# A change to a kernel

A Trainium2 kernel in raw Bass. Each change is traced through the code before it is run; then its result is given, and at the end why.

## The inputs

The reference program's inputs, by name, type and shape:

~~~text
x: float32 [8, 256, 256]
ctx_1024: float32 [8, 256, 256]
mask_BxS2_ff1: float32 [8, 256]
g_xattn: float32 [2]
g_ffn: float32 [2]
L0_ffn_Wg: float32 [256, 16]
L0_ffn_bg: float32 [16]
L0_ffn_W1: float32 [16, 256, 1024]
L0_ffn_b1: float32 [16, 1024]
L0_ffn_W2: float32 [16, 1024, 256]
L0_ffn_b2: float32 [16, 256]
L1_xattn_wq: float32 [256, 256]
L1_xattn_wk: float32 [256, 256]
L1_xattn_wv: float32 [256, 256]
L1_xattn_ln_gamma: float32 [256]
L1_xattn_ln_beta: float32 [256]
L1_xattn_dense_w: float32 [256, 256]
L1_xattn_dense_b: float32 [256]
L1_ffn_rn_g: float32 [256]
L1_ffn_rn_b: float32 [256]
L1_ffn_router_w: float32 [8, 256]
L1_ffn_router_b: float32 [8]
L1_ffn_ln_g: float32 [8, 256]
L1_ffn_ln_b: float32 [8, 256]
L1_ffn_w1: float32 [8, 256, 1024]
L1_ffn_b1: float32 [8, 1024]
L1_ffn_w2: float32 [8, 1024, 256]
L1_ffn_b2: float32 [8, 256]
~~~

## The kernel

This version passes the check below. Parts that the changes do not touch are left out, as marked.

~~~python
from contextlib import ExitStack
import numpy as np
import concourse.bass as bass
from concourse import mybir
F32, BF16, I32 = mybir.dt.float32, mybir.dt.bfloat16, mybir.dt.int32
ACT = mybir.ActivationFunctionType
ALU = mybir.AluOpType
AX = mybir.AxisListType
P = 128
B, S, D = 8, 256, 256
NT = B * S // P
H, DH = 16, 16
HU = 8
NU = 2 * B
# ... lines 15 to 20 left out
    def __init__(self, c, reg=None):
        self.c, self.reg = c, reg
# ... lines 23 to 32 left out
    def turn(self, m, a):
        k = a * (self.c // m + 1)
        return k if self.reg is None else self.reg * (a * (4 // m)) + k
# ... lines 36 to 42 left out
def wait(e, sem, value):
    if not isinstance(value, int):
        e.wait_ge(sem, value)
        if e.engine in TICKS:
# ... lines 47 to 57 stand in the diff
    with e.Fori(0, LOOPS, 1) as i:
        for j in range(4):
            step(Unit(LOOP_FROM + j, i))
    for n in range(LOOP_FROM + 4 * LOOPS, last + 1):
# ... lines 62 to 68 stand in the diff
        ps = lambda n, s, d: ctx.enter_context(nc.psum_tensor(n, s, d))
        sem = top
        stats, mv, vare, mhalf, rstd, nmr = K["ln"]
# ... lines 72 to 90 left out
        S1 = [ps(f"S1{i}", [P, 2, S], F32) for i in range(2)]
        S2 = [ps(f"S2{i}", [P, 2, 2, S], F32) for i in range(2)]
        O = ps("O", [P, 512], F32)
        M = ps("M", [P, 512], F32)
# ... lines 95 to 99 left out
        s_st, s_rs, s_dv = sem("s_st"), sem("s_rs"), sem("s_dv")
# ... lines 101 to 104 left out
        s_m = [sem(f"s_m{i}") for i in range(4)]
# ... lines 106 to 119 stand in the diff
            load(x_sb, x, 0, s_x)
            load(ctx_sb, ctx_in, 0, s_cx)
            e.dma_start(gates[:, 0:2], g_x.rearrange("(a n) -> a n", a=1).to_broadcast([P, 2])).then_inc(s_g, 16)
            e.dma_start(gates[:, 4:6], g_f.rearrange("(a n) -> a n", a=1).to_broadcast([P, 2])).then_inc(s_g, 16)
# ... lines 124 to 127 left out
            def step(n):
                if n.reg is None and n.c == 0:
                    load(ctx_sb, ctx_in, 3, s_cx)
                    for i in range(2, len(GROUPS)):
                        load(x_sb, x, i, s_x)
# ... lines 133 to 138 stand in the diff
                    e.dma_start(q6[KR:KM, m.mod(4), :, :],
# ... lines 140 to 160 left out
            over_units(e, step, -2, NU)
# ... lines 162 to 169 stand in the diff
                ins.then_inc(s_cst, 1)
                e.wait_ge(s_cst, c[0])
            e.memset(mhalf[:], -0.5).then_inc(s_cst, 1)
            e.memset(x_sb[:, NT:, :], 0.0).then_inc(s_cst, 1)
# ... lines 174 to 205 left out
            def step(n):
# ... lines 207 to 238 left out
                if n.valid():
                    r = n.mod(4)
                    wait(e, s_pv, (n - 4).times(2, 3))
                    e.tensor_copy(v32[:, r, :, :, 0:DH],
                                  ctx_sb[:, bass.ds(n.tile(), 2), P * n.mod(2):P * n.mod(2) + P].rearrange(
# ... lines 244 to 249 stand in the diff
            e.memset(K["tri"][:], 1.0).then_inc(s_zr, 1)
            e.memset(K["onesf"][:], 1.0).then_inc(s_zr, 1)
            e.wait_ge(s_zr, 4)
# ... lines 253 to 261 stand in the diff
                    t = n.tile() + c
                    e.activation(qn[:, n.mod(2), c:c + 1, :], x_sb[:, bass.ds(t, 1), P * n.mod(2):P * n.mod(2) + P],
                                 ACT.Identity, bias=nmr[:, bass.ds(t, 1)], scale=rstd[:, bass.ds(t, 1)]).then_inc(s_qn, 1)
# ... lines 265 to 274 left out
            def step(n):
                m, u = n - 2, n + 2
                first = n.reg is None and n.c < 0
                if first:
                    if n.c == -1:
                        e.wait_ge(s_nm, 2)
# ... lines 281 to 286 stand in the diff
                    wait(e, s_tt, u.times(1, 1))
                    if u.reg is not None or u.c >= 2:
# ... lines 289 to 314 left out
            e.wait_ge(s_nm, 1)
            e.wait_ge(s_cst, 5)
            normalise(Unit(0))
            e.wait_ge(s_g, 32)
# ... lines 319 to 327 stand in the diff
                e.scalar_tensor_tensor(nmr[:, sl], mv[:, sl, 0], -1.0, rstd[:, sl], ALU.mult, ALU.mult).then_inc(s_nm, 1)
# ... lines 329 to 355 left out
            def heads(n, a, b):
                for h in range(a, b):
# ... lines 358 to 360 left out
                    e.tensor_reduce(nm[:, n.mod(2), h, :], S1[h % 2][:], axis=AX.X, op=ALU.max, negate=True
                                    ).then_inc(s_mx, 1)
            def step(n):
# ... lines 364 to 369 stand in the diff
                    wait(e, s_p1, u.times(1, 1))
# ... lines 371 to 381 left out
                if n.reg is None and n.c <= 1:
# ... lines 383 to 396 stand in the diff
                wait(e, s_cu, u.times(1, 1))
                wait(e, s_mte, (u - 4).times(1, 1))
# ... lines 399 to 452 left out
            def step(n):
# ... lines 454 to 457 left out
                for u in range(4):
# ... lines 459 to 471 left out
                    if project is not None and n.c >= 0 and u // 2 < project[1] - project[0]:
# ... lines 473 to 475 left out
                        else:
                            lin.multiply(e, t, product)
                    if u == 1 and (m - 1).valid():
# ... lines 479 to 490 stand in the diff
    def __call__(self, ins):
        ins.then_inc(self.sem, 1)
        self.count += 1
        self.e.wait_ge(self.sem, self.count)
FF = 1024
NJ = FF // P
E0, CAP = 16, P
E1 = 8
TOK = B * S
# ... lines 500 to 502 left out
def clear_rows(e, table, K):
    for i in range(table.shape[0] // 1024):
# ... lines 505 to 573 stand in the diff
    c(e.tensor_tensor(w, lg, mx.unsqueeze(2).to_broadcast(sh), ALU.is_equal))
    c(e.tensor_tensor(w, w, iw, ALU.mult))
    c(e.tensor_reduce(wm, w, axis=AX.X, op=ALU.max))
    c(e.tensor_tensor(oh, w, wm.unsqueeze(2).to_broadcast(sh), ALU.is_equal))
def keep_clock(e, bank, K, n):
    for _ in range(n):
        e.matmul(bank, K["onesb"][:], K["onesb"][:, 0:1].to_broadcast([P, bank.shape[1]]), start=True, stop=True)
# ... lines 581 to 588 left out
class Head:
    def __init__(self, sync, tensor, scalar, vector, pool, stored, gates=None):
        self.sync, self.tensor, self.scalar, self.vector, self.pool = sync, tensor, scalar, vector, pool
# ... lines 592 to 599 stand in the diff
    GR, YR = 8, 4
    AHEAD = GR - 2
    with ExitStack() as ctx:
        sb = lambda n, s, d: ctx.enter_context(nc.sbuf_tensor(pre + n, s, d))
        rows = sb("rows", [P, GR, D], F32)
# ... lines 605 to 609 left out
        HP, Y, T = banks
        turned, product = [t[:, 0:D] for t in T], [HP[1][:, 4 * i:4 * i + 4, :].rearrange("p a b -> p (a b)") for i in range(2)]
# ... lines 612 to 614 left out
        s_st = [sem(f"{pre}st{i}") for i in range(YR)]
        s_t, s_te, s_hp, s_h, s_d, s_y = (sem(pre + n) for n in ("t", "te", "hp", "h", "d", "y"))
# ... lines 617 to 750 left out
def top2_tiles(nc, sem, K, table, cols, load, load_small, out, s_gt, head, banks):
    w1, w2, s_w1, s_w2, ready = K["w1"], K["w2"], K["s_w1"], K["s_w2"], K["w_ready"]
    WR, tiles = len(s_w1), SLOTS
    GR, YR = 8, 4
    AHEAD = GR - 2
    with ExitStack() as ctx:
        sb = lambda n, s: ctx.enter_context(nc.sbuf_tensor("e1_" + n, s, F32))
        rows = sb("rows", [P, GR, D])
# ... lines 759 to 764 left out
        HP, Y, T = banks
# ... lines 766 to 770 left out
        s_t, s_te, s_hp, s_h, s_d, s_b, s_y, s_z = (sem("e1_" + n) for n in ("t", "te", "hp", "h", "d", "b", "y", "z"))
# ... lines 772 to 915 left out
# ... lines 916 to 925 stand in the diff
# ... lines 926 to 942 left out
def list_table(c, e, table, lists, n, f, ii, s_tab):
    used, part, tile = (lists[:, n * i:n * i + n] for i in range(3))
    c(e.tensor_copy(f[:, 0, :], part))
    c(e.scalar_tensor_tensor(f[:, 0, :], tile, float(P), f[:, 0, :], ALU.mult, ALU.add))
    c(e.tensor_copy(ii, f[:, 0, :]))
# ... lines 948 to 970 stand in the diff
            ohp = sb2("ohp", [P, NT, P], BF16)
            rhs = sb2("rhs", [P, NT, 3, E0], BF16)
# ... lines 973 to 1008 stand in the diff
                e.wait_ge(K["s_zero"], K["n_zero"])
                e.wait_ge(s_tab, 1)
# ... lines 1011 to 1038 stand in the diff
                e.wait_ge(s_b1, 3)
                prefix_counts(e, Cv, oh, E0, K["tri"], K["onesb"]).then_inc(s_cn, 1)
                lin.project(e, IN_ROUTING, IN_GAP, turned, products)
                e.wait_ge(s_rt, 1)
# ... lines 1043 to 1054 stand in the diff
                lin.keep_product(e, copy, IN_FIRST, products, lin.value)
                lin.keep_turned(e, copy, IN_ROUTING, turned)
                lin.keep_turned(e, copy, IN_ROUTING + 1, turned)
                e.wait_ge(s_io, 4)
                e.wait_ge(s_rt, 1)
                list_scaled(e, rhs, part, None, s_sd)
# ... lines 1061 to 1078 stand in the diff
                e.wait_ge(s_cn, 1)
                c(e.tensor_tensor(w[:], Cv, oh[:], ALU.mult))
# ... lines 1081 to 1086 stand in the diff
                c(e.reciprocal(g, se))
                c(e.scalar_tensor_tensor(gk[:], g, gates[:, 6:7], keep, ALU.mult, ALU.mult))
                e.wait_ge(s_cn, 2)
                list_table(c, e, table, L[:, 256:256 + 3 * E0], E0, lf, li[:], s_tab)
            def load(e, n, second, dst, s, free):
                free()
                load_w0(e, a, n, second, dst, s)
# ... lines 1094 to 1098 left out
def load_w0(e, a, n, second, dst, s):
    if second:
        src = a["L0_ffn_W2"].rearrange("e (j p) d -> p (e j) d", p=P)[:, bass.ds(n.times(NJ), NJ), :]
    else:
        src = a["L0_ffn_W1"].rearrange("e (k p) f -> p (e k) f", p=P)[:, bass.ds(n.times(2), 2), :]
    e.dma_start(dst, src).then_inc(s, 16)
EPS_K, EPS_LN = 1e-6, 1e-6
HW = P + HU
ROWS = NT + 4
class KeysValues:
# ... lines 1109 to 1114 stand in the diff
        self.db = sb("c_db", [1, D], F32)
        self.crow = sb("c_row", [ROWS, P], F32)
        self.ccol = sb("c_col", [P, ROWS], F32)
# ... lines 1118 to 1120 left out
        self.s_kt, self.s_ke, self.s_kp, self.s_kr, self.s_kc = (sem("kv_" + n) for n in ("kt", "ke", "kp", "kr", "kc"))
        self.s_kg, self.s_cm, self.s_cw, self.s_kb, self.s_ks, self.s_kf, self.s_kz, self.s_kd = (
            sem("kv_" + n) for n in ("kg", "cm", "cw", "kb", "ks", "kf", "kz", "kd"))
# ... lines 1124 to 1130 stand in the diff
# ... lines 1131 to 1142 left out
    def load(self, e):
# ... lines 1144 to 1149 left out
        e.dma_start(self.bet[:], row("ln_beta").to_broadcast([P, D])).then_inc(s, 16)
        e.dma_start(self.db[:], row("dense_b")).then_inc(s, 16)
        e.dma_start(self.crow[0:NT, :], a["mask_BxS2_ff1"].rearrange("b (c p) -> (b c) p", p=P)).then_inc(s, 16)
        e.dma_start(self.crow[NT:NT + 2, :], a["L1_xattn_ln_gamma"].rearrange("(k p) -> k p", p=P)).then_inc(s, 16)
# ... lines 1154 to 1160 stand in the diff
        self.mean, self.eps = sb("mean", [P, 6]), sb("eps", [P, 1])
# ... lines 1162 to 1166 left out
    def turn(self, e, t, turned, arrived=None):
        e.wait_ge(self.s_ke, t)
        if arrived is not None:
            for i, (t0, t1) in enumerate(GROUPS):
                if t0 <= t < t1:
                    e.wait_ge(arrived[i], 16)
        for k in range(2):
            i = e.transpose(turned[t % 2][:, P * k:P * k + P], self.K["ctx"][:, t, P * k:P * k + P], self.K["identf"][:])
        i.then_inc(self.s_kt, 1)
    def multiply(self, e, t, product):
        e.wait_ge(self.s_wkv, 32)
        e.wait_ge(self.s_ke, t + 1)
        wait(e, self.s_kr, t - 1)
        for k in range(2):
            i = e.matmul(product[t % 2], self.ctxT[:, t % 2, k, :], self.wkv[:, k, :], start=(k == 0), stop=(k == 1))
        i.then_inc(self.s_kp, 1)
    def project(self, e, first, end, turned, product, arrived=None):
        self.turn(e, first, turned, arrived)
        for t in range(first, end):
            if t + 1 < end:
                self.turn(e, t + 1, turned, arrived)
            self.multiply(e, t, product)
    def keep_turned(self, e, copy, t, turned):
        e.wait_ge(self.s_kt, t + 1)
        wait(e, self.s_kp, t - 1)
        copy(self.ctxT[:, t % 2].rearrange("p k t -> p (k t)"), turned[t % 2]).then_inc(self.s_ke, 1)
    def keep_product(self, e, copy, t, product, value):
        e.wait_ge(self.s_kp, t + 1)
        copy(self.key[:, t, :], product[t % 2][:, 0:D])
        copy(value(t), product[t % 2][:, D:2 * D]).then_inc(self.s_kr, 1)
# ... lines 1197 to 1202 left out
    def keep_scalar(self, e, first, end, turned, product, value):
        self.keep(e, lambda o, i: e.activation(o, i, ACT.Copy), first, end, turned, product, value)
# ... lines 1205 to 1221 left out
    def scalar(self, e, t):
        e.wait_ge(self.s_kb, 4 * t + 4)
        wait(e, self.s_kf, 5 * (t - 1))
        e.activation(self.rs[:, t % 2, :], self.mv[:, t % 2, :, 1], ACT.Sqrt, bias=self.eps[:]).then_inc(self.s_ks, 1)
# ... lines 1226 to 1266 left out
    def vector(self, e, n, means):
        if n == 1:
            self.centre(e, means)
        if n + LEAD < NT:
            self.moments(e, n + LEAD)
        if n + LEAD - 1 < NT:
            self.complete(e, n + LEAD - 1)
    def pool(self, e, n):
        if n == 0:
            e.wait_ge(self.s_kr, NT)
            e.memset(self.values[:, :, 0:1], 1.0)
            e.memset(self.values[:, :, VW - 1:VW], 1.0)
        if n < NT:
            t = n
            em = self.ccol[:, t:t + 1]
            e.wait_ge(self.s_kz, t + 1)
            e.wait_ge(self.s_kf, 5 * t + 5)
            e.tensor_scalar(self.key[:, t, :], self.key[:, t, :], em, None, ALU.mult)
            e.tensor_scalar(self.value(t), self.tk[:, t % 2, D:2 * D], em, None, ALU.mult).then_inc(self.s_kd, 1)
EPS_K, EPS_LN = 1e-6, 1e-6
HW = P + HU
ROWS = NT + 4
# ... lines 1289 to 1295 left out
def linear_attention(nc, sem, a, K, out):
    x_sb, gates, lin = K["x"], K["gates"], K["lin"]
    wq, wd, db, gam, bet = lin.wq, lin.wd, lin.db, lin.gam, lin.bet
    with ExitStack() as ctx:
        sb = lambda n, s, d=F32: ctx.enter_context(nc.sbuf_tensor("c_" + n, s, d))
        ps = lambda n: ctx.enter_context(nc.psum_tensor("c_" + n, [P, 512], F32))
# ... lines 1302 to 1305 left out
        xT = sb("xT", [P, 2, 2, P])
# ... lines 1307 to 1316 left out
        eps = sb("eps", [P, 3])
# ... lines 1318 to 1323 left out
        flat = nc.dram_tensor("c_flat", [B, H, S, DH], F32, kind="Internal").ap()
# ... lines 1325 to 1332 left out
        s_ds, s_rz, s_zi, s_zz, s_zt, s_ze, s_lg, s_lge = (
            sem("c_" + n) for n in ("ds", "rz", "zi", "zz", "zt", "ze", "lg", "lge"))
# ... lines 1335 to 1345 left out
        with nc.Block() as block:
            @block.sync
            def _(e):
# ... lines 1349 to 1357 left out
                for b in range(B):
# ... lines 1359 to 1363 left out
                    for t in (2 * b, 2 * b + 1):
                        wait(e, s_ot, t - 3)
# ... lines 1366 to 1373 stand in the diff
                c(e.memset(headm[:], 1.0))
                c(e.affine_select(out=headm[:], in_=headm[:], compare_op=ALU.is_ge, fill=0.0, base=0,
                                  pattern=[[-DH, HU]], channel_multiplier=1))
                c(e.affine_select(out=headm[:], in_=headm[:], compare_op=ALU.is_ge, fill=0.0, base=DH - 1,
                                  pattern=[[DH, HU]], channel_multiplier=-1))
# ... lines 1379 to 1407 left out
                        e.tensor_copy(top["par"][:, :, dst:dst + n], colT[:, r0:r0 + n * E1].rearrange("p (e n) -> p e n", n=n))
# ... lines 1409 to 1490 left out
                def logits(t):
                    e.wait_ge(s_ze, t + 1)
                    for k in range(2):
                        i = e.matmul(LG[:, t, :], zT[:, t % 4, k, :], wr[:, k, :], start=(k == 0), stop=(k == 1))
                    i.then_inc(s_lg, 1)
# ... lines 1496 to 1539 left out
                def root(t):
                    e.wait_ge(s_vq, t + 1)
                    e.activation(rs[:, t % 2], rs[:, t % 2], ACT.Sqrt, bias=eps[:, 0:1]).then_inc(s_sq, 1)
# ... lines 1543 to 1645 left out
                def normalise(t):
                    e.wait_ge(s_rz, t + 1)
                    e.reciprocal(rd[:, t], rd[:, t]).then_inc(s_zi, 1)
                    e.wait_ge(s_zi, t + 1)
                    e.tensor_scalar(z[:, t, :], x_sb[:, t, :], mvd[:, t, 0:1], rd[:, t], ALU.subtract, ALU.mult).then_inc(s_zz, 1)
# ... lines 1651 to 1683 left out
                e.tensor_tensor(top["lg"][:], LG, rbw[:].unsqueeze(1).to_broadcast([P, NT, E1]), ALU.add).then_inc(s_lge, 1)
                e.wait_ge(s_lge, 1)
def top2_layer(nc, sem, a, K, out):
    x_sb, gates = K["x"], K["gates"]
    par, lg = K["top"]["par"], K["top"]["lg"]
    with ExitStack() as ctx:
        sb = lambda n, s, d=F32: ctx.enter_context(nc.sbuf_tensor("d_" + n, s, d))
# ... lines 1691 to 1693 left out
        s_rt, s_et = sem("d_rt"), sem("d_et")
        s_od, s_gc, s_gt = sem("d_od"), sem("d_gc"), sem("d_gt")
        s_sd = [sem("d_scaled_act"), sem("d_scaled_pool")]
        def entry(e, n, k, top):
            return e.value_load(etab[0:1, k, bass.ds(n.times(1), 1)], min_val=0, max_val=top)
        def load(e, n, second, dst, s, free):
            x, new = entry(e, n, 0, E1 - 1), entry(e, n, 1, 1)
            if second:
                src = a["L1_ffn_w2"].rearrange("e (j p) d -> p (e j) d", p=P)[:, bass.ds(x * NJ, NJ), :]
            else:
                src = a["L1_ffn_w1"].rearrange("e (k p) f -> p (e k) f", p=P)[:, bass.ds(x * 2, 2), :]
            free()
            e.dma_start(dst, src, **({} if n.reg is None and n.c < 2 else {"cond": new})).then_inc(s, 16)
# ... lines 1707 to 1710 left out
        with ExitStack() as c2:
# ... lines 1712 to 1735 left out
            C, F = (v[:, 0:4, :].rearrange("p a b -> p (a b)") for v in HP)
# ... lines 1737 to 1847 left out
    ctx = ExitStack()
    K["w1"] = ctx.enter_context(nc.sbuf_tensor(pre + "up", [P, tiles, 2, FF], F32))
    K["w2"] = ctx.enter_context(nc.sbuf_tensor(pre + "down", [P, tiles, NJ, D], F32))
    K["s_w1"] = [sem(f"{pre}up{i}") for i in range(tiles)]
    K["s_w2"] = [sem(f"{pre}down{i}") for i in range(tiles)]
    K["w_ready"] = 0
    return ctx
class Phase:
    def __init__(self, nc):
        self.nc, self.held = nc, []
    def __call__(self, name):
        self.held.append(self.nc.alloc_semaphore(name))
        return self.held[-1]
    def __enter__(self):
        return self
    def __exit__(self, *error):
        if error[0] is None:
            self.nc.clear_and_free_semaphores(self.held)
            self.nc.all_engine_barrier()
def program(nc, a, out):
    with ExitStack() as ctx:
        sb = lambda n, s, d: ctx.enter_context(nc.sbuf_tensor(n, s, d))
        sem = lambda n: ctx.enter_context(nc.semaphore(n))
        K = {"x": sb("x_sb", [P, NT + 2, D], F32), "ctx": sb("ctx_sb", [P, NT + 2, D], F32),
             "gates": sb("gates", [P, 8], F32)}
        for q in (mybir.EngineType.Pool, mybir.EngineType.SP):
            TICKS[q] = ctx.enter_context(nc.semaphore(f"tick_{len(TICKS)}"))
        K["identf"] = sb("identf", [P, P], F32)
# ... lines 1876 to 1878 left out
        K["ln"] = (sb("stats", [P, NT, 6], F32), sb("mv", [P, NT, 2], F32), sb("vare", [P, NT], F32),
                   sb("mhalf", [P, NT], F32), sb("rstd", [P, NT + 2], F32),
                   sb("nmr", [P, NT + 2], F32))
        K["gk0"] = sb("gk0", [P, NT], F32)
        K["rows"] = nc.dram_tensor("rows", [TOK, D], F32, kind="Internal").ap()
# ... lines 1884 to 1888 left out
        tmp = (sb("stats2", [P, NT, 6], F32), sb("mv2", [P, NT, 2], F32), sb("vare2", [P, NT], F32), K["ln"][3],
# ... lines 1890 to 1896 stand in the diff
        with expert_weights(nc, sem, "w0_", K, 4):
# ... lines 1898 to 1906 stand in the diff
# ... lines 1907 to 1922 left out
~~~

## The check

Each version is built for the chip and then run in the instruction-level simulator with its race detector on. The run must end, and the outputs must be finite and agree with the reference within bounds. A version can fail by a data race, a semaphore race, a deadlock, NaN or inf, wrong values, a read of memory that it has not written, or a refusal by the build. The simulator fills memory that was never written with NaN and refuses most reads of bytes that still belong to an earlier tile.

## Change 1, to the kernel above

~~~diff
--- before.py
+++ after.py
@@ -47,11 +47,14 @@
             e.sem_inc(TICKS[e.engine], 1)
     elif value > 0:
         e.wait_ge(sem, value)
-LOOP_FROM, LOOPS = 3, 3
+LOOP_FROM, LOOPS = 3, 2
 GROUPS = ((0, 2), (2, 4), (4, 8), (8, 12), (12, 16))
 STATISTICS_AT = {-2: 1, 0: 2, 1: 3, 2: 4}
 PROJECT_AT = {-2: (0, 2), -1: (2, 7), 0: (7, 9), 1: (9, 10)}
 IN_START, IN_FIRST, IN_ROUTING, IN_GAP = 10, 11, 12, 14
+GT = 4
+MEASURE_AT, ROOT_AT = {13: 0, 14: 1, 15: 2}, {14: 0, 15: 1, 16: 2}
+EARLY = 3 * GT
 def over_units(e, step, first=-2, last=NU + 2):
     for n in range(first, LOOP_FROM):
         step(Unit(n))
@@ -62,7 +65,7 @@
         step(Unit(n))
 def attention(nc, top, a, K):
     x_sb, ctx_sb, gates, identf = K["x"], K["ctx"], K["gates"], K["identf"]
-    next_dve, next_pool, _, _ = K["ln_b"]
+    rows_ln, route = K["ln_b"], K["route"]
     x, ctx_in, g_x, g_f = a["x"], a["ctx_1024"], a["g_xattn"], a["g_ffn"]
     with ExitStack() as ctx:
         sb = lambda n, s, d: ctx.enter_context(nc.sbuf_tensor("a_" + n, s, d))
@@ -106,14 +109,13 @@
         s_s1, s_mx, s_mp, s_mt, s_mte = sem("s_s1"), sem("s_mx"), sem("s_mp"), sem("s_mt"), sem("s_mte")
         s_s2, s_e, s_pv, s_oe, s_ot, s_n = (sem(n) for n in ("s_s2", "s_e", "s_pv", "s_oe", "s_ot", "s_n"))
         s_xw, s_zr, s_nm = sem("s_xw"), sem("s_zr"), sem("s_nm")
-        block = ctx.enter_context(nc.Block())
         lin = K["lin"]
         turned = [O[:, 0:S], S2[1][:, 1].rearrange("p c t -> p (c t)")[:, 0:S]]
         product = [S2[0][:, i].rearrange("p c t -> p (c t)") for i in range(2)]
-        turned_end = [S2[i][:, 0].rearrange("p c t -> p (c t)")[:, 0:S] for i in range(2)]
-        product_end = [v[:].rearrange("p c t -> p (c t)") for v in S1]
-        @block.sync
-        def _(e):
+        xT_turned = [v[:].rearrange("p c t -> p (c t)").rearrange("p (a b t) -> p a b t", a=2, b=2) for v in S1]
+        logits = M[:, 0:NT * E0].rearrange("p (t e) -> p t e", e=E0)
+        route.place_banks(xT_turned, logits)
+        def sync(e):
             def load(dst, src, i, s):
                 t0, t1 = GROUPS[i]
                 e.dma_start(dst[:, t0:t1, :], src.rearrange("b (c p) d -> p (b c) d", p=P)[:, t0:t1, :]).then_inc(s[i], 16)
@@ -133,6 +135,8 @@
                     load(ctx_sb, ctx_in, 4, s_cx)
                 if n.reg is None and n.c == 2:
                     lin.load(e)
+                if n.reg is None and n.c == 13:
+                    route.load(e, a)
                 m = n - 1
                 if m.valid():
                     wait(e, s_mte, m.times(1, 1))
@@ -162,8 +166,7 @@
             e.wait_ge(s_q6[NU % 4], 96 * (NU // 4 + 1))
             e.wait_ge(s_zr, 1)
             clear_rows(e, K["y0"], K)
-        @block.gpsimd
-        def _(e):
+        def pool(e):
             c = [0]
             def cst(ins):
                 c[0] += 1
@@ -244,6 +247,8 @@
                                       "p c (h d) -> p c h d", d=DH)).then_inc(s_v, 1)
                 if n.reg is None and n.c in STATISTICS_AT:
                     rsqrt(STATISTICS_AT[n.c])
+                if n.reg is None and n.c in ROOT_AT:
+                    rows_ln.root(e, ROOT_AT[n.c])
             over_units(e, step, -2, NU)
             e.memset(K["zeros"][:], 0.0).then_inc(s_zr, 1)
             e.memset(K["onesb"][:], 1.0).then_inc(s_zr, 1)
@@ -253,9 +258,8 @@
             e.affine_select(out=K["tri"][:], in_=K["tri"][:], compare_op=ALU.is_gt, fill=0.0, base=0,
                             pattern=[[1, P]], channel_multiplier=-1).then_inc(s_zr, 1)
             e.wait_ge(s_zr, 5)
-            next_pool(e)
-        @block.scalar
-        def _(e):
+            rows_ln.root(e, 3)
+        def scalar(e):
             def normalise(n):
                 wait(e, s_tt, (n - 2).times(1, 1))
                 for c in range(2):
@@ -281,6 +285,8 @@
                     normalise(n + 3)
                 if m.valid():
                     exps(m, 0)
+                if n.reg is None and n.c == NU + 2:
+                    route.keep_turned_scalar(e, 4)
                 if (m - 1).valid():
                     evac(m - 1, 1)
                 if u.prepared():
@@ -319,9 +325,8 @@
             e.activation(gates[:, 2:4], gates[:, 0:2], ACT.Tanh).then_inc(s_tg, 1)
             e.activation(gates[:, 6:8], gates[:, 4:6], ACT.Tanh).then_inc(s_tg, 1)
             over_units(e, step)
-            lin.keep_scalar(e, IN_START, IN_FIRST, turned_end, product_end, lin.staged)
-        @block.vector
-        def _(e):
+            route.keep_turned_scalar(e, 5)
+        def vector(e):
             def shift(g):
                 sl = slice(*GROUPS[g])
                 e.wait_ge(s_rs, g + 1)
@@ -364,6 +369,8 @@
                 m, u = n - 2, n + 2
                 if (m - 1).valid():
                     norm(m - 1, 0)
+                if n.reg is None and n.c == NU + 1:
+                    route.keep_turned_vector(e, 1)
                 if n.valid():
                     heads(n, 0, 3)
                 if u.prepared():
@@ -383,14 +390,27 @@
                     e.memset(k6[KR:KM, n.c + 2].rearrange("p h t -> p (h t)").bitcast(F32), BF16_ONES).then_inc(s_ones, 1)
                 if n.reg is None and n.c == 2:
                     e.wait_ge(s_tg, 2)
-                if n.reg is None and 15 <= n.c <= 17:
-                    e.wait_ge(s_xw, 4 * (n.c - 3))
-                    next_dve(e, n.c - 15, n.c - 15)
+                if n.reg is None and n.c == NU - 1:
+                    rows_ln.shift(e, 0)
+                    route.normalise(e, 0, GT)
+                if n.reg is None and n.c in MEASURE_AT:
+                    g = MEASURE_AT[n.c]
+                    e.wait_ge(s_xw, 4 * 4 * (g + 1))
+                    rows_ln.variances(e, g)
+                if n.reg is None and n.c == NU:
+                    route.keep_turned_vector(e, 0)
+                    rows_ln.shift(e, 1)
+                    route.normalise(e, GT, 2 * GT)
+                    rows_ln.shift(e, 2)
+                    route.normalise(e, 2 * GT, EARLY)
+                if n.reg is None and n.c == NU + 1:
+                    route.keep_turned_vector(e, 2)
+                    route.keep_turned_vector(e, 3)
             over_units(e, step)
             e.wait_ge(s_xw, 4 * NU)
-            next_dve(e, 3, 3)
-        @block.tensor
-        def _(e):
+            rows_ln.variances(e, 3)
+            rows_ln.shift(e, 3)
+        def tensor(e):
             e.wait_ge(s_cst, 18)
             def split_transposes(u):
                 wait(e, s_qn, u.times(2, 2))
@@ -479,12 +499,25 @@
                         out_transposes(m - 1, 1)
                     if u == 2 and m.valid():
                         values(m, 0)
+                    if n.reg is None and n.c >= NU:
+                        router(n.c - NU, u)
                     if u == 3 and m.valid():
                         out_transposes(m, 0)
+            def router(step, u):
+                if step == 0 and u == 1:
+                    e.wait_ge(s_mx, HU * NU)
+                    route.turn(e, 0)
+                if step == 0 and u == 3:
+                    route.turn(e, 1)
+                if step == 1:
+                    route.turn(e, 2 + u)
+                if step == 1 and u == 2:
+                    e.wait_ge(s_mte, NU)
+                    route.multiply(e, 0)
+                if step == 1 and u == 3:
+                    route.multiply(e, 1)
             over_units(e, step)
-            e.wait_ge(s_e, 4 * NU)
-            e.wait_ge(s_mx, HU * NU)
-            lin.project(e, IN_START, IN_FIRST, turned_end, product_end)
+        return Head(sync, tensor, scalar, vector, pool, None)
 class Chain:
     def __init__(self, e, sem, count=0):
         self.e, self.sem, self.count = e, sem, count
@@ -505,69 +538,90 @@
         e.dma_start(table[i * 1024:(i + 1) * 1024, :].rearrange("(p c) d -> p c d", p=P),
                     K["zeros"][:].unsqueeze(1).to_broadcast([P, 8, D])).then_inc(K["s_zero"], 16)
         K["n_zero"] += 16
-GT = 4
-def layer_norm_rows(sem, name, x_sb, tmp, twice=False, eps=1e-5, before=None):
-    stats, mv, vare, mhalf, rstd, nmr = tmp
-    s_st, s_var, s_rs, s_nm, s_out = (sem(name + n) for n in ("_stats", "_var", "_rstd", "_nmr", "_out"))
-    groups, powers = NT // GT, 2 if twice else 1
-    order = [(g, 0) for g in range(groups)] if not twice else (
-        [(0, 0)] + [v for g in range(1, groups) for v in ((g, 0), (g - 1, 1))] + [(groups - 1, 1)])
-    cols = lambda g: slice(GT * g, GT * g + GT)
-    done = [0]
-    def dve(e, first=0, last=groups + powers - 1):
-        def measure(g):
-            tiles = range(GT * g, GT * g + GT)
-            if before is not None:
-                for t in tiles:
-                    ready = before(e, t)
-                e.wait_ge(*ready)
-            for t in tiles:
-                e.bn_stats(stats[:, t, :], x_sb[:, t, :]).then_inc(s_st, 1)
-            done[0] += GT
-            e.wait_ge(s_st, done[0])
-            for t in tiles:
-                e.bn_aggr(mv[:, t, :], stats[:, t, :]).then_inc(s_st, 1)
-            done[0] += GT
-            e.wait_ge(s_st, done[0])
-            e.tensor_scalar(vare[:, cols(g)], mv[:, cols(g), 1], eps, None, ALU.add).then_inc(s_var, 1)
-        def again(g):
-            e.wait_ge(s_rs, order.index((g, 0)) + 1)
-            for other in (rstd[:, cols(g)], rstd[:, cols(g)]):
-                e.tensor_tensor(mv[:, cols(g), 1], mv[:, cols(g), 1], other, ALU.mult).then_inc(s_st, 1)
-                done[0] += 1
-                e.wait_ge(s_st, done[0])
-            e.tensor_scalar(vare[:, cols(g)], mv[:, cols(g), 1], eps, None, ALU.add).then_inc(s_var, 1)
-        def shift(g):
-            e.wait_ge(s_rs, order.index((g, powers - 1)) + 1)
-            if twice:
-                e.tensor_tensor(rstd[:, cols(g)], rstd[:, cols(g)], stats[:, cols(g), 0], ALU.mult).then_inc(s_st, 1)
-                done[0] += 1
-                e.wait_ge(s_st, done[0])
-            e.scalar_tensor_tensor(nmr[:, cols(g)], mv[:, cols(g), 0], -1.0, rstd[:, cols(g)], ALU.mult, ALU.mult).then_inc(s_nm, 1)
-        for i in range(first, last + 1):
-            if i < groups:
-                measure(i)
-            if twice and 0 <= i - 1 < groups:
-                again(i - 1)
-            if 0 <= i - powers < groups:
-                shift(i - powers)
-    def pool(e, first=0, last=len(order) - 1):
-        for i in range(first, last + 1):
-            g, second = order[i]
-            e.wait_ge(s_var, i + 1)
-            e.tensor_tensor(stats[:, cols(g), 0] if second else rstd[:, cols(g)], vare[:, cols(g)], mhalf[:, cols(g)],
-                            ALU.pow).then_inc(s_rs, 1)
-    def act(e, t, out_sb):
-        e.wait_ge(s_nm, t // GT + 1)
-        e.activation(out_sb[:, t, :], x_sb[:, t, :], ACT.Identity, bias=nmr[:, t:t + 1], scale=rstd[:, t:t + 1]
-                     ).then_inc(s_out, 1)
-    def act_ahead(e, t, out_sb):
-        ahead = 6
-        for u in range(ahead if t == 0 else 0):
-            act(e, u, out_sb)
-        if t + ahead < NT:
-            act(e, t + ahead, out_sb)
-    return dve, pool, act_ahead, s_out
+class RowNorm:
+    def __init__(self, sem, name, x_sb, tmp, eps=1e-5):
+        self.stats, self.mv, self.vare, self.mhalf, self.rstd, self.nmr = tmp
+        self.x, self.eps = x_sb, eps
+        self.s_st, self.s_var, self.s_rs, self.s_nm = (sem(name + n) for n in ("_stats", "_var", "_rstd", "_nmr"))
+    def cols(self, g):
+        return slice(GT * g, GT * g + GT)
+    def variances(self, e, g):
+        tiles = range(GT * g, GT * g + GT)
+        for t in tiles:
+            e.bn_stats(self.stats[:, t, :], self.x[:, t, :]).then_inc(self.s_st, 1)
+        e.wait_ge(self.s_st, 2 * GT * g + GT)
+        for t in tiles:
+            e.bn_aggr(self.mv[:, t, :], self.stats[:, t, :]).then_inc(self.s_st, 1)
+        e.wait_ge(self.s_st, 2 * GT * g + 2 * GT)
+        e.tensor_scalar(self.vare[:, self.cols(g)], self.mv[:, self.cols(g), 1], self.eps, None, ALU.add).then_inc(self.s_var, 1)
+    def root(self, e, g):
+        e.wait_ge(self.s_var, g + 1)
+        e.tensor_tensor(self.rstd[:, self.cols(g)], self.vare[:, self.cols(g)], self.mhalf[:, self.cols(g)],
+                        ALU.pow).then_inc(self.s_rs, 1)
+    def shift(self, e, g):
+        e.wait_ge(self.s_rs, g + 1)
+        e.scalar_tensor_tensor(self.nmr[:, self.cols(g)], self.mv[:, self.cols(g), 0], -1.0, self.rstd[:, self.cols(g)],
+                               ALU.mult, ALU.mult).then_inc(self.s_nm, 1)
+COPIED_BY_SCALAR = (4, 5, 7)
+class Router:
+    def __init__(self, sb, K):
+        self.K = K
+        self.wg, self.bg = sb("b_wg", [P, 2, E0], F32), sb("b_bg", [P, E0], F32)
+        self.b1r, self.iw = sb("b_b1r", [P, P], F32), sb("b_iw", [P, E0], F32)
+    def stage(self, sem, norm):
+        self.norm = norm
+        self.s_par, self.s_ln, self.s_la, self.s_t, self.s_te, self.s_ta, self.s_l = (
+            sem("b_" + n) for n in ("par", "ln", "lnact", "t", "te", "ta", "l"))
+        flat = self.K["w1"][:].rearrange("p n k f -> p n (k f)")
+        self.xn = flat[:, 0:2, :].rearrange("p n (t d) -> p (n t) d", d=D)
+        self.xT = flat[:, 2:4, :].rearrange("p n (u a b t) -> p (n u) a b t", a=2, b=2, t=P)
+    def place_banks(self, T, logits):
+        self.T, self.logits = T, logits
+    def load(self, e, a):
+        e.dma_start(self.wg[:], a["L0_ffn_Wg"].rearrange("(k p) e -> p k e", p=P)).then_inc(self.s_par, 16)
+        e.dma_start(self.bg[:], a["L0_ffn_bg"].rearrange("(o n) -> o n", o=1).to_broadcast([P, E0])).then_inc(self.s_par, 16)
+        e.dma_start(self.b1r[:], a["L0_ffn_b1"].rearrange("e (j i) -> (e j) i", i=P)).then_inc(self.s_par, 16)
+    def normalise(self, e, first, end):
+        e.wait_ge(self.norm.s_nm, first // GT + 1)
+        for t in range(first, end):
+            e.tensor_scalar(self.xn[:, t, :], self.K["x"][:, t, :], self.norm.rstd[:, t:t + 1], self.norm.nmr[:, t:t + 1],
+                            ALU.mult, ALU.add).then_inc(self.s_ln, 1)
+    def normalise_scalar(self, e, first, end):
+        e.wait_ge(self.norm.s_nm, first // GT + 1)
+        for t in range(first, end):
+            e.activation(self.xn[:, t, :], self.K["x"][:, t, :], ACT.Identity, bias=self.norm.nmr[:, t:t + 1],
+                         scale=self.norm.rstd[:, t:t + 1]).then_inc(self.s_la, 1)
+    def copied(self, e, u):
+        if u in COPIED_BY_SCALAR:
+            e.wait_ge(self.s_ta, COPIED_BY_SCALAR.index(u) + 1)
+        else:
+            e.wait_ge(self.s_te, u + 1 - sum(v < u for v in COPIED_BY_SCALAR))
+    def turn(self, e, u):
+        if 2 * u + 2 <= LATE:
+            e.wait_ge(self.s_ln, 2 * u + 2)
+        else:
+            e.wait_ge(self.s_la, 2 * u + 2 - LATE)
+        if u >= 2:
+            self.copied(e, u - 2)
+        for t in range(2):
+            for k in range(2):
+                i = e.transpose(self.T[u % 2][:, t, k, :], self.xn[:, 2 * u + t, P * k:P * k + P], self.K["identf"][:])
+        i.then_inc(self.s_t, 1)
+    def keep_turned_vector(self, e, u):
+        e.wait_ge(self.s_t, u + 1)
+        e.tensor_copy(self.xT[:, u], self.T[u % 2]).then_inc(self.s_te, 1)
+    def keep_turned_scalar(self, e, u):
+        e.wait_ge(self.s_t, u + 1)
+        e.activation(self.xT[:, u], self.T[u % 2], ACT.Copy).then_inc(self.s_ta, 1)
+    def multiply(self, e, u):
+        if u == 0:
+            e.wait_ge(self.s_par, 48)
+        self.copied(e, u)
+        for t in range(2):
+            for k in range(2):
+                i = e.matmul(self.logits[:, 2 * u + t, :], self.xT[:, u, t, k, :], self.wg[:, k, :], start=(k == 0), stop=(k == 1))
+        i.then_inc(self.s_l, 1)
+LATE = NT - 2
 def first_max(c, e, lg, ne, mx, w, wm, oh, iw):
     sh = [P, NT, ne]
     c(e.tensor_reduce(mx, lg, axis=AX.X, op=ALU.max))
@@ -592,8 +646,8 @@
         self.stored, self.gates = stored, gates
 def tile_banks(nc, ctx, pre):
     ps = lambda n, s: ctx.enter_context(nc.psum_tensor(pre + n, s, F32))
-    return ([ps(f"HP{i}", [P, NJ, P]) for i in range(2)], [ps(f"Y{i}", [P, 512]) for i in range(2)],
-            [ps(f"T{i}", [P, 512]) for i in range(2)])
+    HP, T = [ps(f"HP{i}", [P, NJ, P]) for i in range(2)], [ps(f"T{i}", [P, 512]) for i in range(2)]
+    return HP, [ps(f"Y{i}", [P, 512]) for i in (1, 0)][::-1], T
 def expert_tiles(nc, sem, pre, K, tiles, rows_dram, y_dram, table, func, cols, load, load_small, side, head, banks):
     w1, w2, s_w1, s_w2, ready = K["w1"], K["w2"], K["s_w1"], K["s_w2"], K["w_ready"]
     WR = len(s_w1)
@@ -916,10 +970,10 @@
 def number_rows(e, place, part, ttile, k, s):
     for dst, pattern, base, mul in ((place, [[1, P]], 0, 0), (part, [[0, NT]], 0, 1), (ttile, [[1, NT]], k * NT, 0)):
         e.iota(dst[:], pattern=pattern, base=base, channel_multiplier=mul, allow_small_or_imprecise_dtypes=True).then_inc(s, 1)
-def store_rows(e, rows_dram, src, s_ln, s):
-    for g in range(NT // GT):
-        if s_ln is not None:
-            e.wait_ge(s_ln, GT * g + GT)
+def store_rows(e, rows_dram, src, s, groups=range(NT // GT), ready=None):
+    for g in groups:
+        if ready is not None:
+            ready(g)
         e.dma_start(rows_dram.rearrange("(t p) d -> p t d", p=P)[:, GT * g:GT * g + GT, :], src[:, GT * g:GT * g + GT, :]
                     ).then_inc(s, 16)
 def mark_places(e, oh_pos, pos, place, s):
@@ -948,23 +1002,19 @@
     e.tensor_scalar(table[:, :, 0], ii, TOK - 1, None, ALU.bitwise_and).then_inc(s_tab, 1)
     c(e.scalar_tensor_tensor(f[:, 1, :], used, -float(SKIP), f[:, 0, :], ALU.mult, ALU.add))
     e.tensor_scalar(table[:, :, 1], f[:, 1, :], float(SKIP), None, ALU.add).then_inc(s_tab, 1)
-def switch_layer(nc, sem, a, K):
-    x_sb, gates = K["x"], K["gates"]
+def switch_layer(nc, sem, a, K, before):
+    gates, route = K["gates"], K["route"]
     with ExitStack() as ctx:
         sb = lambda n, s, d: ctx.enter_context(nc.sbuf_tensor("b_" + n, s, d))
         gk = K["gk0"]
         table = sb("table", [P, E0, 2], I32)
         b1T = sb("b1T", [P, E0 * NJ], F32)
-        s_par, s_b1, s_rt, s_sc, s_sd = (sem("b_" + n) for n in ("par", "b1", "rt", "sc", "scaled"))
+        s_b1, s_rt, s_sc, s_sd = (sem("b_" + n) for n in ("b1", "rt", "sc", "scaled"))
         lin = K["lin"]
         lin.place(ctx, nc)
         with ExitStack() as c2:
             sb2 = lambda n, s, d: c2.enter_context(nc.sbuf_tensor("b_" + n, s, d))
-            wg = sb2("wg", [P, 2, E0], F32)
-            bg = sb2("bg", [P, E0], F32)
-            b1r = sb2("b1r", [P, P], F32)
-            xT = sb2("xT", [P, 4, 2, 2, P], F32)
-            lg, w, iw, ex = (sb2(n, [P, NT, E0], F32) for n in ("lg", "w", "iw", "ex"))
+            lg, w, ex = (sb2(n, [P, NT, E0], F32) for n in ("lg", "w", "ex"))
             oh = sb2("oh", [P, NT, E0], BF16)
             place = sb2("place", [P, P], BF16)
             part, ttile = sb2("part", [P, NT], F32), sb2("ttile", [P, NT], F32)
@@ -973,36 +1023,47 @@
             lf = sb2("lf", [P, 2, E0], F32)
             li = sb2("li", [P, E0], I32)
             t1 = sb2("t1", [P, 8, NT], F32)
-            TB = 2
             banks = tile_banks(nc, c2, "e0_")
             HP, (L, C), TT = banks
-            T = [HP[0][:, 4 * i:4 * i + 4, :].rearrange("p (a b) t -> p a b t", b=2) for i in range(TB)]
+            biases = HP[0][:, 0:2, :]
             turned = [t[:, 0:D] for t in TT]
             products = [HP[1][:, 4 * i:4 * i + 4, :].rearrange("p a b -> p (a b)") for i in range(2)]
-            Lv = L[:, 0:NT * E0].rearrange("p (t e) -> p t e", e=E0)
             Cv = C[:, 0:NT * E0].rearrange("p (t e) -> p t e", e=E0)
-            ln_dve, _, ln_act, s_ln = K["ln_b"]
-            xn = sb2("xn", [P, NT, D], F32)
-            s_t, s_te, s_l, s_cn, s_ex, s_r2, s_io, s_tab, s_oh = (
-                sem("b_" + n) for n in ("t", "te", "l", "cn", "ex", "r2", "io", "tab", "oh"))
-            N_PAR, N_IO = 48, 4
-            AT_OH, AT_EX = 6, 7
+            s_cn, s_ex, s_r2, s_io, s_tab, s_oh = (sem("b_" + n) for n in ("cn", "ex", "r2", "io", "tab", "oh"))
+            N_IO = 4
+            AT_LG, AT_OH, AT_EX = 1, 6, 7
             def route_sync(e):
-                e.dma_start(wg[:], a["L0_ffn_Wg"].rearrange("(k p) e -> p k e", p=P)).then_inc(s_par, 16)
-                e.dma_start(bg[:], a["L0_ffn_bg"].rearrange("(o n) -> o n", o=1).to_broadcast([P, E0])).then_inc(s_par, 16)
-                e.dma_start(b1r[:], a["L0_ffn_b1"].rearrange("e (j i) -> (e j) i", i=P)).then_inc(s_par, 16)
-                store_rows(e, K["rows"], xn, s_ln, s_sc)
-                for n in range(K["w_ready"]):
-                    load_w0(e, a, Unit(n), 0, K["w1"][:, n], K["s_w1"][n])
-                    if n == 2:
-                        e.wait_ge(lin.s_kc, 2)
-                    load_w0(e, a, Unit(n), 1, K["w2"][:, n], K["s_w2"][n])
+                before.sync(e)
+                load = lambda n, second: load_w0(e, a, Unit(n), second, K["w2" if second else "w1"][:, n],
+                                                 K["s_w2" if second else "s_w1"][n])
+                def ready(g):
+                    e.wait_ge(route.s_ln, min(GT * g + GT, LATE))
+                    if g == 3:
+                        e.wait_ge(route.s_la, NT - LATE)
+                store_rows(e, K["rows"], route.xn, s_sc, range(3), ready)
+                load(0, 1)
+                load(1, 1)
+                store_rows(e, K["rows"], route.xn, s_sc, (3,), ready)
+                e.wait_ge(route.s_t, NT // 2)
+                e.wait_ge(s_sc, 16 * (NT // GT))
+                load(0, 0)
+                load(1, 0)
+                e.wait_ge(route.s_l, NT // 2)
+                load(2, 0)
+                e.wait_ge(lin.s_kc, 2)
+                load(2, 1)
+                load(3, 0)
+                load(3, 1)
                 e.wait_ge(s_b1, 2)
             def route_pool(e):
-                e.iota(iw[:], pattern=[[0, NT], [-1, E0]], base=E0, channel_multiplier=0,
+                before.pool(e)
+                e.iota(route.iw[:], pattern=[[-1, E0]], base=E0, channel_multiplier=0,
                        allow_small_or_imprecise_dtypes=True).then_inc(s_io, 1)
+                e.wait_ge(route.s_l, NT // 2)
                 number_rows(e, place, part, ttile, 0, s_io)
+                e.wait_ge(lin.s_kr, IN_FIRST)
                 lin.unstage(e)
+                e.wait_ge(s_io, N_IO)
                 e.wait_ge(s_rt, 1)
                 list_scaled(e, rhs, None, ttile[:], s_sd)
                 e.wait_ge(s_sc, 16 * (NT // GT))
@@ -1011,28 +1072,19 @@
             def stored(e):
                 e.wait_ge(s_tab, 2)
             def route_tensor(e):
-                def logits(u):
-                    e.wait_ge(s_te, u + 1)
-                    for t in range(2):
-                        for k in range(2):
-                            i = e.matmul(Lv[:, 2 * u + t, :], xT[:, u % 4, t, k, :], wg[:, k, :], start=(k == 0), stop=(k == 1))
-                    i.then_inc(s_l, 1)
-                keep_clock(e, C[:], K, 8)
-                e.wait_ge(s_par, 48)
-                for u in range(NT // 2):
-                    keep_clock(e, C[:], K, 1)
-                    e.wait_ge(s_ln, 2 * u + 2)
-                    wait(e, s_te, u - TB + 1)
-                    for t in range(2):
-                        for k in range(2):
-                            i = e.transpose(T[u % TB][:, t, k, :], xn[:, 2 * u + t, P * k:P * k + P], K["identf"][:])
-                    i.then_inc(s_t, 1)
-                    if u >= 2:
-                        logits(u - 2)
-                logits(NT // 2 - 2)
-                logits(NT // 2 - 1)
-                e.transpose(T[0][:, 0, 0, :], b1r[:], K["identf"][:])
-                e.transpose(T[0][:, 0, 1, 0:ROWS], lin.crow[:], K["identf"][0:ROWS, 0:ROWS]).then_inc(s_b1, 1)
+                before.tensor(e)
+                lin.turn(e, IN_START, turned)
+                route.multiply(e, 2)
+                route.multiply(e, 3)
+                lin.multiply(e, IN_START, products)
+                route.multiply(e, 4)
+                route.multiply(e, 5)
+                route.turn(e, 6)
+                route.turn(e, 7)
+                route.multiply(e, 6)
+                route.multiply(e, 7)
+                e.transpose(biases[:, 0, :], route.b1r[:], K["identf"][:])
+                e.transpose(biases[:, 1, 0:ROWS], lin.crow[:], K["identf"][0:ROWS, 0:ROWS]).then_inc(s_b1, 1)
                 lin.project(e, IN_FIRST, IN_ROUTING, turned, products)
                 keep_clock(e, C[:], K, 2)
                 e.wait_ge(s_r2, AT_OH)
@@ -1043,12 +1095,15 @@
                 e.wait_ge(s_sd, 2)
                 list_products(e, L[:, 256:256 + 3 * E0], ohp, rhs, True, True, s_oh, 0).then_inc(s_cn, 1)
             def route_scalar(e):
-                for t in range(NT):
-                    ln_act(e, t, xn)
+                before.scalar(e)
+                copy = lambda o, i: e.activation(o, i, ACT.Copy)
+                lin.keep_turned(e, copy, IN_START, turned)
+                lin.keep_product(e, copy, IN_START, products, lin.staged)
+                route.normalise_scalar(e, LATE, NT)
+                route.keep_turned_scalar(e, 7)
                 e.wait_ge(s_b1, 1)
-                e.activation(b1T[:], T[0][:, 0, 0, :], ACT.Copy).then_inc(s_b1, 1)
-                e.activation(lin.ccol[:], T[0][:, 0, 1, 0:ROWS], ACT.Copy).then_inc(s_b1, 1)
-                copy = lambda o, i: e.activation(o, i, ACT.Copy)
+                e.activation(b1T[:], biases[:, 0, :], ACT.Copy).then_inc(s_b1, 1)
+                e.activation(lin.ccol[:], biases[:, 1, 0:ROWS], ACT.Copy).then_inc(s_b1, 1)
                 lin.keep_turned(e, copy, IN_FIRST, turned)
                 e.wait_ge(s_r2, AT_EX)
                 e.activation(ex[:], ex[:], ACT.Exp).then_inc(s_ex, 1)
@@ -1061,18 +1116,16 @@
                 lin.keep_product(e, copy, IN_ROUTING, products, lin.value)
                 lin.keep_product(e, copy, IN_ROUTING + 1, products, lin.value)
             def route_vector(e):
-                ln_dve(e, 4)
-                for u in range(NT // 2):
-                    e.wait_ge(s_t, u + 1)
-                    wait(e, s_l, u - 3)
-                    e.tensor_copy(xT[:, u % 4], T[u % TB][:]).then_inc(s_te, 1)
-                e.wait_ge(s_l, NT // 2)
-                e.wait_ge(s_io, N_IO)
-                e.wait_ge(s_par, N_PAR)
+                before.vector(e)
+                route.normalise(e, EARLY, LATE)
+                route.keep_turned_vector(e, 6)
+                e.wait_ge(route.s_l, NT // 2)
                 c = Chain(e, s_r2)
                 mx, wm, pos, keep, sl, g, se = (t1[:, i, :] for i in range(7))
-                c(e.tensor_tensor(lg[:], Lv, bg[:].unsqueeze(1).to_broadcast([P, NT, E0]), ALU.add))
-                first_max(c, e, lg[:], E0, mx, w[:], wm, oh[:], iw[:])
+                c(e.tensor_tensor(lg[:], route.logits, route.bg[:].unsqueeze(1).to_broadcast([P, NT, E0]), ALU.add))
+                assert c.count == AT_LG
+                e.wait_ge(s_io, 1)
+                first_max(c, e, lg[:], E0, mx, w[:], wm, oh[:], route.iw[:].unsqueeze(1).to_broadcast([P, NT, E0]))
                 assert c.count == AT_OH
                 c(e.tensor_tensor(ex[:], lg[:], mx.unsqueeze(2).to_broadcast([P, NT, E0]), ALU.subtract))
                 assert c.count == AT_EX
@@ -1081,6 +1134,7 @@
                 c(e.tensor_reduce(pos, w[:], axis=AX.X, op=ALU.add))
                 c(e.tensor_scalar(keep, pos, float(CAP), None, ALU.is_lt))
                 e.tensor_copy(rhs[:, :, 0, :], oh[:]).then_inc(s_rt, 1)
+                e.wait_ge(s_io, N_IO)
                 mark_places(e, ohp, pos, place[:], s_oh)
                 e.wait_ge(s_ex, 1)
                 c(e.tensor_reduce(se, ex[:], axis=AX.X, op=ALU.add))
@@ -1109,6 +1163,7 @@
     def __init__(self, a, sb, sem, K, rows):
         self.a, self.K, self.key = a, K, rows
         self.wkv = sb("c_wkv", [P, 2, 2 * D], F32)
+        self.ctxT = sb("c_ctxT", [P, 2, 2, P], F32)
         self.wq = sb("c_wq", [P, 2, D], F32)
         self.wd = sb("c_wd", [P, 2, D], F32)
         self.gam, self.bet = sb("c_gam", [P, D], F32), sb("c_bet", [P, D], F32)
@@ -1124,7 +1179,6 @@
     def stage(self):
         flat = self.K["w2"][:].rearrange("p n j d -> p (n j d)")
         flat = flat[:, 2 * NJ * D:4 * NJ * D]
-        self.ctxT = flat[:, 0:4 * P].rearrange("p (r k t) -> p r k t", r=2, k=2)
         self.y0 = self.K["w1"][:, 0:2].rearrange("p n k f -> p (n k f)").rearrange("p (t d) -> p t d", d=D)
         self.staging = flat[:, 4 * P:4 * P + (IN_FIRST + 1) * VW].rearrange("p (t w) -> p t w", w=VW)
     def staged(self, t):
@@ -1154,7 +1208,6 @@
         e.dma_start(self.crow[NT + 2:ROWS, :], a["L1_xattn_ln_beta"].rearrange("(k p) -> k p", p=P)).then_inc(s, 16)
     def place(self, ctx, nc):
         sb = lambda n, s: ctx.enter_context(nc.sbuf_tensor("kv_" + n, s, F32))
-        self.ctxT = sb("ctxT", [P, 2, 2, P])
         self.st, self.mv, self.rs = sb("st", [P, 2, 2, 6]), sb("mv", [P, 2, 2, 2]), sb("rs", [P, 2, 2])
         self.tk = sb("tk", [P, 2, 2 * D])
         self.ones = sb("ones", [P, P])
@@ -1366,8 +1419,8 @@
                         e.dma_start(mixed[:, t % 4, :],
                                     flat[b].rearrange("h (r i) d -> (h r) (i d)", i=DH)[P * (t % 2):P * (t % 2) + P, :]
                                     ).then_inc(s_mi[t % 4], 16)
-                store_rows(e, out.rearrange("b s d -> (b s) d"), x_sb, s_x2, K["s_kept"])
-                store_rows(e, K["rows"], z, s_zz, K["s_kept"])
+                store_rows(e, out.rearrange("b s d -> (b s) d"), x_sb, K["s_kept"], ready=lambda g: e.wait_ge(s_x2, GT * g + GT))
+                store_rows(e, K["rows"], z, K["s_kept"], ready=lambda g: e.wait_ge(s_zz, GT * g + GT))
             @block.gpsimd
             def _(e):
                 c = Chain(e, s_cst)
@@ -1890,7 +1943,7 @@
                sb("rstd2", [P, NT], F32), sb("nmr2", [P, NT], F32))
         rows = sb("rows_sb", [P, NT, D], F32)
         K["lin"] = KeysValues(a, sb, sem, K, rows)
-        K["ln_b"] = layer_norm_rows(sem, "b_ln", K["x"], tmp)
+        K["route"] = Router(sb, K)
         K["z"] = rows
         K["top"] = {"par": sb("top_par", [P, E1, N_COL], F32), "lg": sb("top_lg", [P, NT, E1], F32)}
         K["s_kept"] = sem("s_kept")
@@ -1898,9 +1951,9 @@
             K["w_ready"] = 4
             K["lin"].stage()
             with Phase(nc) as phase:
-                attention(nc, phase, a, K)
-            with Phase(nc) as phase:
-                switch_layer(nc, phase, a, K)
+                K["ln_b"] = RowNorm(phase, "b_ln", K["x"], tmp)
+                K["route"].stage(phase, K["ln_b"])
+                switch_layer(nc, phase, a, K, attention(nc, phase, a, K))
             with Phase(nc) as phase:
                 linear_attention(nc, phase, a, K, out)
         with Phase(nc) as sem, expert_weights(nc, sem, "w1_", K, 2):
~~~

### Trace

1. The diff in order.
 - `LOOPS` 3 to 2. `GT`, `MEASURE_AT`, `ROOT_AT` and `EARLY` added.
 - `attention` loses its Block and returns `Head(sync, tensor, scalar, vector, pool, None)`. `xT_turned` views S1, `logits` views M.
 - Sync: `route.load` at 13. Pool: `root` at 14, 15, 16 and at the end. Scalar: copies of turns 4 and 5.
 - Vector: variances, shifts, normalises, copies 0 to 3. Tensor: `router`; the waits on s_e and s_mx before `lin.project` go.
 - `RowNorm` and `Router` replace `layer_norm_rows`. xn sits in w1 tiles 0-1, xT in tiles 2-3.
 - `tile_banks` allocates HP, T, Y1, Y0. `store_rows` gets groups and a callback.
 - `switch_layer` is built in the same phase as attention, with each engine calling `before.*` first.
 - `ctxT` becomes a permanent 2 KiB buffer.

2. Loop split. The loop covers units 3..10 and the tail starts at 11. All new constants (13 to 18) are at least 11, so each meets `n.reg is None`. Pool and sync run to 16, the others to 18; the last ROOT_AT key is 16. Nothing is skipped.

3. Norm counts. A group is 4 tiles, two batches, four units, and s_xw has 4 per unit. Group 0 waits for 16, group 1 for 32, group 2 for 48 at step 15; the old code also waited for 48 there. Group 3 waits for 64. s_st waits are 4 and 8 for g=0, 28 and 32 for g=3, matching eight increments per group. s_var, s_rs and s_nm reach 4.

4. Vector/Pool cycle? Vector 13 gives s_var 1, Pool 14 gives s_rs 1, Vector 15 shifts 0. Vector 14 feeds Pool 15, and Vector 15 feeds Pool 16. Vector 16 waits for s_rs 2 and 3. In Pool 16 nothing printed ahead of `root` needs Vector 16, since `n.valid()` is false for 16. The rest of the Pool step is left out.

5. Turn counts. Vector normalises 4+4+4+2=14 tiles and Scalar 2.
 - `turn(6)` waits for s_ln 14, `turn(7)` for s_la 2.
 - Vector copies 0,1,2,3,6, so `copied` asks te 1,2,3,4,5. Scalar copies 4,5,7 and gives ta 1,2,3.
 - `turn(0)` at step 16, u=1, needs s_ln 2 (Vector 15) and s_mx 128 (Vector 15 heads).
 - `turn(1)` comes at u=3 before `out_transposes(m, 0)`. Vector 17 starts with copy 1.
 - `turn(3)` needs te 2. `turn(4)` and `turn(5)` need te 3 and 4, given at the end of Vector 17, and copies 2 and 3 need only s_t 3 and 4. No cycle appears.

6. End of the streams. Tensor: lin.turn(10), multiply 2,3, lin.multiply(10), multiply 4,5, turn 6,7, multiply 6,7. Scalar: copy 5, keep_turned(10), keep_product(10), normalise 14,15, copy 7. `lin.multiply` needs s_ke 11, given by Scalar after copy 5, which needs s_t 6 from step 17. Vector copy 6 needs s_t 7. This progresses.

7. PSUM addresses. Attention: S1 banks 0,1; S2 banks 2-5; O bank 6; M bank 7. Switch: HP 0-3, T 4,5, Y1 6, Y0 7. `[::-1]` returns [Y0, Y1], so L is bank 7, the bank of `logits`, and list products at column 256 lie beyond the 256 logits columns. The reversed allocation is needed and right.

8. Do new writers meet old readers in PSUM?
 - Turns in S1 follow s_mx 128, so the reductions have finished.
 - `lin.turn` writes bank 4 with the s_e wait gone. Values of unit 15 need the exps of unit 15, and those matmuls are earlier on Tensor; their exact wait is left out.
 - `multiply(0)` writes M after s_mte 16. Whether `out_transposes` also uses M is left out. `turned` borrows O only before step 2, consistent with O being the output bank.
 - Biases in bank 0 follow multiply 6, which waited te 5, so the Vector read of turn 6 is complete.

9. w1 and w2 reuse. xn: 2 x 2048 floats = 16 tiles of 256. xT: 4096 floats = 8 x 512. `load(0,0)` and `load(1,0)` follow s_t 8 and the full s_sc 64, covering the transposes and the stores that read xn. `load(2,0)` follows s_l 8, after every read of xT. w2 tiles 2,3 hold staging and wait for s_kc 2; w2 tiles 0,1 are loaded early and no printed line uses them. `y0` is a view used later. Closed.

10. SBUF reuse without a barrier. Attention's ExitStack closes at `return`, so switch tensors may take its bytes while both streams run. First writes: Pool `place`, Vector `lg`, both after s_l 8; Scalar `b1T` after s_b1. s_l 8 implies Tensor past attention, Vector past copy 6 and Scalar past copy 7. Pool's `root(3)` is behind s_nm 4. These engines are covered.

11. DMAs into attention buffers? Sync ends with `e.wait_ge(s_q6[NU % 4], 96 * (NU // 4 + 1))`, that is 480 on slot 0, while units 0,4,8,12 make only four turns. A fifth turn, for a padding unit 16, seems to exist. Only Sync is seen to wait for it; s_l does not depend on that Sync wait. If Tensor never consumes that turn, `lg` or `place` could overlap q6 unordered. Tensor's q6 waits and the buffer order are left out, so this stays open.

12. Smaller points. `iw` is [P,E0] broadcast over NT, written once by Pool before s_io 1; Vector waits 1, then 4 before `place`. `crow` is still read behind a wait on s_par 48 and s_wkv 32, as in the old order. `tensor_scalar` takes two fp32 [P,1] pointers, legal. The SBUF total and semaphore total cannot be formed.

13. Weighing. All printed counts close, with no cycle and matching banks. The riskiest new access is Vector's `lg` write over freed attention bytes, closed for the compute engines by `e.wait_ge(route.s_l, NT // 2)` and not fully for the last q6 transfer. A pass is forecast, with a data race there as the leading alternative.

Verdict before the run: it passes the check (chance of passing: 62 in 100).

### Result

The version passed the check.

## Why change 1 passed

A near version failed with a data race:

~~~text
RaceCondition: Single-core race (core 0)
READ(b_ttile) without proper synchronization with prior op WRITE(b_ttile) which is Pool instruction #190, but this READ is only synchronized with Pool instructions through #187.
Prior Instruction I-5370 :  PL Iota out=[dt.float32@b_ttile_set:[[16, 128], [1, 16]]] pattern=[[1, 16]] base=0 channel_multiplier=0  update:S[b_io]++1
Current Instruction I-5377 :  PL TensorTensor wait:S[b_rt]>=1 out=[dt.bfloat16@b_rhs_set+32:[[768, 128], [48, 16], [1, 16]]] in=[dt.bfloat16@b_rhs_set:[[768, 128], [48, 16], [1, 16]], dt.float32@b_ttile_set:[[16, 128], [1, 16], [0, 16]]] op=AluOpType.mult  update:S[b_scaled]++1
~~~

From that version to this one:

~~~diff
--- before.py
+++ after.py
@@ -1064,4 +1064,5 @@
                 e.wait_ge(lin.s_kr, IN_FIRST)
                 lin.unstage(e)
+                e.wait_ge(s_io, N_IO)
                 e.wait_ge(s_rt, 1)
                 list_scaled(e, rhs, None, ttile[:], s_sd)
~~~

The easiest place to break was Pool's read of `ttile` in `list_scaled(e, rhs, None, ttile[:], s_sd)`. In the kernel before the change, Vector ran `e.wait_ge(s_io, N_IO)` before its routing chain. A Pool wait on `s_rt` then implied all four iotas. The change moves Vector's full wait below the `s_rt` increment and leaves only `e.wait_ge(s_io, 1)` above it. `s_rt` therefore vouches for the `iw` iota alone. The added Pool wait, `e.wait_ge(s_io, N_IO)` with `N_IO = 4`, covers `iw`, `place`, `part` and `ttile`.

The near version lacks exactly that line. Its message names I-5370, the `b_ttile` Iota, as Pool instruction #190, and I-5377, waiting only for `S[b_rt]>=1`, as synchronized through #187. Four consecutive iotas make #187 likely the `iw` one.

The deciding rule comes from the message: Pool program order alone does not order this write and read. The Trainium skill's GPSIMD page warns only about partitions written by a different core. Both operands here span 128 partitions from `b_ttile`, so each core likely reads its own writes. The page's hazard does not cover this pair, and the checker is stricter. Chip behaviour is not run.

The trace in hindsight. The forecast was right. No step examined the line that the near version shows to matter. Step 12 came nearest: "Vector waits 1, then 4 before `place`" is true, but it did not ask what `s_rt` still guaranteed to Pool.

Step 5 is false in "Vector 17 starts with copy 1": `norm(m - 1, 0)` comes first, for unit 14. The counts in steps 3, 6 and 9 hold on recount.

Steps 4, 8 and 11 rested on left-out lines, and step 11's fifth turn was a guess. Step 11 is also wrong that Sync ends with the `s_q6` wait: `e.wait_ge(s_zr, 1)` and `clear_rows(e, K["y0"], K)` follow it. The pass shows that the checker found no race on q6, bank 4 or M, and that space and semaphores sufficed. It does not show what the fifth turn carries.

To carry over. When a wait on one engine is split or moved below an increment, list every other engine that relied on that increment to cover the earlier writes. Include the engine that made those writes, because this checker does not accept Pool program order for a Pool read.
